# A change to a kernel

A Trainium2 kernel in raw Bass. Each change is traced through the code before it is run; then its result is given, and at the end why.

## The inputs

From the reference program:

~~~python
kernel_name = 'mk_xattn_ffn_d4_seqx_r8_7108c0'
~~~

The reference program's inputs, by name, type and shape:

~~~text
x: float32 [4, 512, 128]
ctx_1024: float32 [4, 77, 128]
mask_BxS2_bk0: bool [4, 77]
L0_xattn_Wq: float32 [128, 1024]
L0_xattn_Wk: float32 [128, 1024]
L0_xattn_Wv: float32 [128, 1024]
L0_xattn_Wo: float32 [1024, 128]
L0_xattn_bo: float32 [128]
L0_ffn_norm_weight: float32 [128]
L0_ffn_gate_weight: bfloat16 [8, 128]
L0_ffn_gate_bias: bfloat16 [8]
L0_ffn_mlp1_weight: bfloat16 [8, 256, 128]
L0_ffn_mlp1_bias: bfloat16 [8, 256]
L0_ffn_mlp2_weight: bfloat16 [8, 128, 128]
L0_ffn_mlp2_bias: bfloat16 [8, 128]
L1_xattn_wq_w: float32 [128, 128]
L1_xattn_wq_b: float32 [128]
L1_xattn_wk_w: float32 [128, 128]
L1_xattn_wk_b: float32 [128]
L1_xattn_wv_w: float32 [128, 128]
L1_xattn_wv_b: float32 [128]
L1_xattn_dense_w: float32 [128, 128]
L1_xattn_dense_b: float32 [128]
L1_ffn_Wr: float32 [128, 8]
L1_ffn_W1: float32 [8, 128, 512]
L1_ffn_W2: float32 [8, 512, 128]
L2_xattn_W: float32 [128, 256]
L2_xattn_b: float32 [128]
L2_ffn_W1: float32 [8, 128, 512]
L2_ffn_b1: float32 [8, 512]
L2_ffn_W2: float32 [8, 512, 128]
L2_ffn_b2: float32 [8, 128]
L3_xattn_W: float32 [128, 128]
L3_xattn_b: float32 [128]
L3_ffn_gate_w: float32 [8, 128]
L3_ffn_w1: float32 [8, 128, 128]
L3_ffn_w2: float32 [8, 128, 128]
L3_ffn_w3: float32 [8, 128, 128]
L3_ffn_w1s: float32 [1, 128, 128]
L3_ffn_w2s: float32 [1, 128, 128]
L3_ffn_w3s: float32 [1, 128, 128]
~~~

## The kernel

This version passes the check below. Parts that the changes do not touch are left out, as marked.

~~~python
import numpy as np
import concourse.bass as bass
from concourse import mybir
from contextlib import ExitStack
F32 = mybir.dt.float32
BF16 = mybir.dt.bfloat16
U8 = mybir.dt.uint8
U32 = mybir.dt.uint32
I32 = mybir.dt.int32
ALU = mybir.AluOpType
ACT = mybir.ActivationFunctionType
AXX = mybir.AxisListType.X
P = 128
B, SEQ, D = 4, 512, 128
G, J = B, SEQ // P
T = G * J
M = 77
H = 16
DH0, DH1 = 64, D // H
HM = H * M
NK = -(-HM // P)
CH = [min(P, HM - P * k) for k in range(NK)]
HEADS = [(0, 5), (5, 10), (10, 16)]
E = 8
F = 512
FC = F // P
CAP = T * P // E
LN_EPS = 1e-5
LIMIT, ALPHA = 7.0, 1.702
MASKED = -1e30
NU = 5 * J
STAGES = ["a0", "f0", "a1", "f1", "a2", "f2", "a3", "f3"]
HEADED = ["a0", "a1"]
SIGNALS = {k: [(s, G) for s in STAGES] for k in ("st", "mv", "ve", "rstd", "ln", "xt", "xte")}
SIGNALS |= {k: [(s, 3 * T) for s in HEADED] + [("a3", G)] for k in ("sc", "sub", "pt")}
SIGNALS |= {k: [(s, T) for s in HEADED] + [("a2", G), ("a3", G)] for k in ("out",)}
SIGNALS |= {k: [(s, T) for s in HEADED] for k in ("sm", "rs", "p")}
SIGNALS |= {"mx": [(s, 3 * T) for s in HEADED], "exp": [("a0", T), ("a1", T), ("a3", G)],
            "pte": [("a0", 4 * T), ("a1", 4 * T), ("a3", G)], "xb": [("a0", G), ("a1", G), ("a2", G)],
            "x": [("a0", T), ("f0", G), ("a1", T), ("a2", G), ("a3", T), ("f3", T)],
            "q": [("a1", G), ("a3", G)], "qe": [("a1", G), ("a3", G)],
            "lg": [("f0", G), ("f1", G), ("f3", G)], "lge": [("f0", G), ("f1", G), ("f3", G)],
            "gap": [("f0", G), ("f1", G), ("a3", G), ("f3", G)], "gexp": [("f0", G), ("f1", G), ("f3", G)],
            "acc": [("f0", E * G), ("f1", E * G), ("f2", E * G)],
            "h": [("f1", E * FC * G), ("f2", E * FC * G)],
            "dn": [("f0", E * G), ("f1", E * FC * G), ("f2", E * FC * G), ("f3", NU * G)],
            "up": [("f0", E * G), ("f1", E * FC * G), ("f2", E * FC * G), ("f3", NU * G)]}
SIGNALS |= {k: [("f0", G), ("f2", G)] for k in ("cs", "ct", "cte", "b2", "b2e")}
HORD = [0, 2, 4, 6, 1, 3, 5, 7, 8, 10, 12, 14, 9, 11, 13, 15]
class Steps:
    def __init__(self, eng, sem, base=0):
        self.eng, self.sem, self.base, self.n = eng, sem, base, 0
    def __call__(self, ins):
        self.n += 1
        ins.then_inc(self.sem, 1)
        self.eng.wait_ge(self.sem, self.base + self.n)
def build(nc, A, out):
    ctx = ExitStack()
    with ctx:
        def sb(name, shape, dt=F32):
            return ctx.enter_context(nc.sbuf_tensor(name, shape, dt))
        sems = {}
        def sem(name):
            stage, _, signal = name.partition("_")
            if stage in STAGES and signal in SIGNALS:
                name = signal
            if name not in sems:
                sems[name] = ctx.enter_context(nc.semaphore(name))
            return sems[name]
        def at(name, n):
            stage, _, signal = name.partition("_")
            base = 0
            for s, count in SIGNALS.get(signal, ()):
                if s == stage:
                    return sem(name), n + base
                base += count
            assert stage not in STAGES or signal not in SIGNALS, name
            return sem(name), n
        X = sb("X", [P, T, D])
        xn = sb("xn", [P, J, D])
        xnT = sb("xnT", [P, G, SEQ])
        grpT = sb("grpT", [P, J, P])
        queT = sb("queT", [P, J, P])
        ident = sb("ident", [P, P])
        identb = sb("identb", [P, P], BF16)
        ctxr = sb("ctxr", [M, B, D])
        ctxT = sb("ctxT", [P, B * M])
        prb = sb("prb", [P, 4, HM])
        prT = sb("prT", [P, 2, NK * P])
        R1 = sb("R1", [P, B * HM + B * NK * P])
        R2 = sb("R2", [P, B * HM + B * NK * P])
        R3 = sb("R3", [P, 2 * E * F])
        keys0 = R1[:, 0:B * HM].rearrange("p (b n) -> p b n", b=B)
        vals0 = R1[:, B * HM:].rearrange("p (b k n) -> p b k n", b=B, k=NK)
        keys1 = R2[:, 0:B * HM].rearrange("p (b n) -> p b n", b=B)
        vals1 = R2[:, B * HM:].rearrange("p (b k n) -> p b k n", b=B, k=NK)
        w1_l1 = R3[:, 0:E * F].rearrange("p (e n) -> p e n", e=E)
        w2_l1 = R3[:, E * F:].rearrange("p (e c n) -> p e c n", e=E, c=FC)
        w1_l2 = R1[:, 0:E * F].rearrange("p (e n) -> p e n", e=E)
        w2_l2 = R1[:, B * HM:B * HM + E * F].rearrange("p (e c n) -> p e c n", e=E, c=FC)
        w13_l3 = R2[:, 0:9 * 256].rearrange("p (e n) -> p e n", e=9)
        w2_l3 = R2[:, 9 * 256:9 * 384].rearrange("p (e n) -> p e n", e=9)
        wq = R3[:, 0:1024]
        wk = R3[:, 1024:2048]
        wv = R3[:, 2048:3072]
        wo = R3[:, 3072:4096].rearrange("p (c n) -> p c n", c=8)
        wqT = R3[:, 4096:5120].rearrange("p (c n) -> p c n", c=8)
        kT = R3[:, 5120:5120 + 8 * B * M].rearrange("p (c n) -> p c n", c=8)
        vT = prT[:, :, :].rearrange("p a n -> p (a n)")[:, 0:8 * B * M].rearrange("p (c n) -> p c n", c=8)
        vstage = R2[0:M, 0:B * H * D].rearrange("p (b h n) -> p b h n", b=B, h=H)
        prbf = prb[:, :, :].rearrange("p a n -> p (a n)")
        kvT1 = prbf[:, 0:2 * B * M].rearrange("p (a n) -> p a n", a=2)
        vblk = prbf[:, 640:640 + 2 * HM].rearrange("p (a n) -> p a n", a=2)
        csB = prbf[:, 3200:3200 + B * P].rearrange("p (b n) -> p b n", b=B)
        acc = prbf[:, 0:T * D].rearrange("p (t n) -> p t n", t=T)
        hid = prbf[:, 2048:2048 + 4 * SEQ].rearrange("p (a n) -> p a n", a=4)
        mlpg = prT[:, 0, 0:2 * SEQ].rearrange("p (a n) -> p a n", a=2)
        mlpl = prT[:, 1, 0:2 * SEQ].rearrange("p (a n) -> p a n", a=2)
        w4r = sb("w4r", [P, 4, D])
        w4T = sb("w4T", [P, 4, D])
        w3r = sb("w3r", [P, 3, D])
        w3T = sb("w3T", [P, 3, D])
        gw3r = sb("gw3r", [E, D])
        gw3T = sb("gw3T", [P, E])
        wr1 = sb("wr1", [P, E])
        gw0r = sb("gw0r", [E, D], BF16)
        gw0T = sb("gw0T", [P, E], BF16)
        m1r = prT[:, 1, 0:1024].bitcast(BF16).rearrange("p (e n) -> p e n", e=E)
        m1T = sb("m1T", [P, E * 2, P], BF16)
        m2r = prT[:, 0, 0:512].bitcast(BF16).rearrange("p (e n) -> p e n", e=E)
        m2T = sb("m2T", [P, E, P])
        m1br = sb("m1br", [E, 2 * P], BF16)
        m1bT = sb("m1bT", [P, 2, E])
        m2b = sb("m2b", [E, D], BF16)
        m2bf = sb("m2bf", [E, D])
        b1r = sb("b1r", [E * FC, P])
        b1T = sb("b1T", [P, E * FC])
        b2r = sb("b2r", [E, D])
        nwB = sb("nwB", [P, D])
        gbB = sb("gbB", [P, E], BF16)
        boB = sb("boB", [P, 3, D])
        cols = sb("cols", [P, 4])
        rowc = sb("rowc", [P, B, D])
        ypT = sb("ypT", [P, B * M])
        maskw = sb("maskw", [P, M], I32)
        maskf = sb("maskf", [P, B, M])
        blk = sb("blk", [P, H])
        lower = sb("lower", [P, P], BF16)
        onesb = sb("onesb", [P, P], BF16)
        iota = sb("iota", [P, E])
        nhalf = sb("nhalf", [P, J])
        pad = sb("pad", [P, 1])
        st = sb("st", [P, J, 6])
        mv = sb("mv", [P, J, 2])
        ve = sb("ve", [P, J])
        rstd = sb("rstd", [P, J])
        mx = sb("mx", [P, 2, H])
        sm = sb("sm", [P, 2, H])
        rs = sb("rs", [P, 2, H])
        csum = sb("csum", [P, B])
        C9 = sb("C9", [P, J, E + 1])
        C = sb("C", [P, T, E])
        cT = sb("cT", [E, J, P])
        lg = sb("lg", [P, J, E])
        lgb = sb("lgb", [P, J, E], BF16)
        m8 = sb("m8", [P, J, E])
        i8 = sb("i8", [P, J, E], U32)
        i8f = sb("i8f", [P, J, E])
        gs = sb("gs", [P, 8, J])
        gi = sb("gi", [P, J], I32)
        eq = sb("eq", [P, 2, J, E])
        oneh = sb("oneh", [P, J, E], BF16)
        seen = sb("seen", [P, J, E], BF16)
        seenf = sb("seenf", [P, E])
        nT = sb("nT", [P, G, SEQ], BF16)
        nTg = sb("nTg", [P, J, P], BF16)
        nrm = sb("nrm", [P, J, D], BF16)
        xc = sb("xc", [P, T, D], BF16)
        xcg = sb("xcg", [P, J, D], BF16)
        accb = sb("accb", [P, J, D], BF16)
        vwd = nc.dram_tensor("vwd", [B, M, H, D], F32, kind="Internal").ap()
        bank = [ctx.enter_context(nc.psum_tensor(f"bank{i}", [P, 512], F32)) for i in range(8)]
        def b4(i):
            return bank[i][:, :].rearrange("p (j n) -> p j n", j=4)
        def bb(i):
            return bank[i][:, :].bitcast(BF16).rearrange("p (j n) -> p j n", j=8)
        block = ctx.enter_context(nc.Block())
        J_CTX, J_WQ, J_K, J_A, J_V, J_VW = 0, 1, 3, 11, 27, 35
        J_W4 = J_VW + 16
        J_K1, J_V1 = J_W4 + 1, J_W4 + 2
        J_VB = J_V1 + 1
        J_W3 = J_VB + 3 * B
        J_SM = J_W3 + 1
        J_M1 = J_SM + 1
        J_M2 = J_M1 + 2
        J_SMB = J_M2 + 1
        J_ROW = J_SMB + 1
        J_YP = J_ROW + 1
        J_END = J_YP + 1
        @block.sync
        def _(sp):
            sp.dma_start(ctxr[:, :, :], A["ctx_1024"].rearrange("b m d -> m b d")).then_inc(sem("ld_ctx"), 16)
            sp.dma_start(wq, A["L0_xattn_Wq"]).then_inc(sem("ld_wq"), 16)
            sp.dma_start(wk, A["L0_xattn_Wk"]).then_inc(sem("ld_wk"), 16)
            sp.dma_start(X[:, :, :], A["x"].rearrange("b (j p) d -> p (b j) d", p=P)).then_inc(sem("ld_x"), 16)
            sp.dma_start(wv, A["L0_xattn_Wv"]).then_inc(sem("ld_wv"), 16)
            sp.dma_start(wo, A["L0_xattn_Wo"].rearrange("(c p) n -> p c n", p=P)).then_inc(sem("ld_wo"), 16)
            for n, w in enumerate(["wq_w", "wk_w", "wv_w", "dense_w"]):
                sp.dma_start(w4r[:, n, :], A["L1_xattn_" + w]).then_inc(sem("ld_w4"), 16)
            for n, w in enumerate(["L1_xattn_wq_b", "L1_xattn_wk_b", "L1_xattn_wv_b", "L3_xattn_b"]):
                sp.dma_start(cols[:, n:n + 1], A[w].rearrange("(p a) -> p a", a=1)).then_inc(sem("ld_cols"), 16)
            for n, w in enumerate(["L0_xattn_bo", "L1_xattn_dense_b", "L2_xattn_b"]):
                sp.dma_start(boB[:, n, :], A[w].rearrange("(a n) -> a n", a=1).partition_broadcast(P)
                             ).then_inc(sem("ld_bo"), 16)
            sp.dma_start(w3r[:, 0:2, :], A["L2_xattn_W"].rearrange("p (a n) -> p a n", a=2)).then_inc(sem("ld_w3"), 16)
            sp.dma_start(w3r[:, 2, :], A["L3_xattn_W"]).then_inc(sem("ld_w3"), 16)
            sp.dma_start(gw3r[:, :], A["L3_ffn_gate_w"]).then_inc(sem("ld_small"), 16)
            sp.dma_start(b1r[:, :], A["L2_ffn_b1"].rearrange("e (c p) -> (e c) p", p=P)).then_inc(sem("ld_small"), 16)
            sp.dma_start(gw0r[:, :], A["L0_ffn_gate_weight"]).then_inc(sem("ld_small"), 16)
            sp.dma_start(m1br[:, :], A["L0_ffn_mlp1_bias"]).then_inc(sem("ld_small"), 16)
            sp.dma_start(m2b[:, :], A["L0_ffn_mlp2_bias"]).then_inc(sem("ld_later"), 16)
            sp.dma_start(b2r[:, :], A["L2_ffn_b2"]).then_inc(sem("ld_later"), 16)
            sp.dma_start(wr1[:, :], A["L1_ffn_Wr"]).then_inc(sem("ld_later"), 16)
            sp.dma_start(nwB[:, :], A["L0_ffn_norm_weight"].rearrange("(a n) -> a n", a=1).partition_broadcast(P)
                         ).then_inc(sem("ld_later"), 16)
            sp.dma_start(gbB[:, :], A["L0_ffn_gate_bias"].rearrange("(a n) -> a n", a=1).partition_broadcast(P)
                         ).then_inc(sem("ld_later"), 16)
            sp.dma_start(maskw[:, :], A["mask_BxS2_bk0"].rearrange("(a n) -> a n", a=1).partition_broadcast(P)
                         ).then_inc(sem("ld_later"), 16)
            for b in range(B):
                sp.wait_ge(*at("prep_ev", J_VW + 4 * (b + 1)))
                sp.dma_start(vwd[b, :, :, :], vstage[:, b, :, :]).then_inc(sem("vw_out"), 16)
            sp.wait_ge(*at("vw_out", 16 * B))
            for b in range(B):
                for h in range(H):
                    r = h * M
                    while r < (h + 1) * M:
                        n = min((h + 1) * M, (r // P + 1) * P) - r
                        sp.dma_start(vals0[r % P:r % P + n, b, r // P, :], vwd[b, r - h * M:r - h * M + n, h, :]
                                     ).then_inc(sem("vw_in"), 16)
                        r += n
            sp.wait_ge(*at("prep_mm", J_VW + 16))
            sp.dma_start(m1r, A["L0_ffn_mlp1_weight"].rearrange("e (i two) h -> i e (two h)", two=2)
                         ).then_inc(sem("ld_m"), 16)
            sp.dma_start(m2r, A["L0_ffn_mlp2_weight"].rearrange("e h i -> h e i")).then_inc(sem("ld_m"), 16)
            sp.dma_start(w1_l1, A["L1_ffn_W1"].rearrange("e d f -> d e f")).then_inc(sem("ld_w1_l1"), 16)
            sp.dma_start(w2_l1, A["L1_ffn_W2"].rearrange("e (c p) n -> p e c n", p=P)).then_inc(sem("ld_w2_l1"), 16)
            sp.wait_ge(*at("a0_out", T))
            sp.dma_start(w1_l2, A["L2_ffn_W1"].rearrange("e d f -> d e f")).then_inc(sem("ld_w1_l2"), 16)
            sp.dma_start(w2_l2, A["L2_ffn_W2"].rearrange("e (c p) n -> p e c n", p=P)).then_inc(sem("ld_w2_l2"), 16)
            sp.wait_ge(*at("a1_out", T))
            for n, (w1, w3, w2) in enumerate([("w1", "w3", "w2"), ("w1s", "w3s", "w2s")]):
                e0, ne = (0, E) if n == 0 else (E, 1)
                sp.dma_start(w13_l3[:, e0:e0 + ne, 0:P], A["L3_ffn_" + w1].rearrange("e d n -> d e n")
                             ).then_inc(sem("ld_w_l3"), 16)
                sp.dma_start(w13_l3[:, e0:e0 + ne, P:2 * P], A["L3_ffn_" + w3].rearrange("e d n -> d e n")
                             ).then_inc(sem("ld_w_l3"), 16)
                sp.dma_start(w2_l3[:, e0:e0 + ne, :], A["L3_ffn_" + w2].rearrange("e d n -> d e n")
                             ).then_inc(sem("ld_w_l3"), 16)
            with sp.Fori(0, G) as g:
                sp.wait_ge(*at("f3_x", J * (g + 1)))
                sp.dma_start(out.rearrange("b (j p) d -> p b j d", p=P)[:, g, :, :], X[:, :, :].rearrange(
                    "p (b j) d -> p b j d", b=B)[:, g, :, :]).then_inc(sem("stored"), 16)
            sp.wait_ge(*at("stored", 16 * G))
        NPIECE = sum((((h + 1) * M - 1) // P) - (h * M // P) + 1 for h in range(H)) * B
        @block.gpsimd
        def _(pool):
            c = Steps(pool, sem("consts"))
            c(pool.memset(ident[:, :], 0.0))
            c(pool.affine_select(out=ident[:, :], in_=ident[:, :], compare_op=ALU.not_equal, fill=1.0,
                                 base=0, pattern=[[-1, P]], channel_multiplier=1))
            c(pool.tensor_copy(identb[:, :], ident[:, :]))
            c(pool.memset(nhalf[:, :], -0.5))
            c(pool.memset(blk[:, :], 1.0))
            c(pool.affine_select(out=blk[:, :], in_=blk[:, :], compare_op=ALU.is_ge, fill=0.0,
                                 base=0, pattern=[[-DH1, H]], channel_multiplier=1))
            c(pool.affine_select(out=blk[:, :], in_=blk[:, :], compare_op=ALU.is_ge, fill=0.0,
                                 base=DH1 - 1, pattern=[[DH1, H]], channel_multiplier=-1))
            c(pool.memset(onesb[:, :], 1.0))
            c(pool.affine_select(out=lower[:, :], in_=onesb[:, :], compare_op=ALU.is_gt, fill=0.0,
                                 base=0, pattern=[[1, P]], channel_multiplier=-1))
            c(pool.iota(i8[:, 0, :].bitcast(I32), pattern=[[1, E]], base=0, channel_multiplier=0))
            c(pool.tensor_copy(iota[:, :], i8[:, 0, :].bitcast(I32)))
            pool.wait_ge(*at("ld_later", 96))
            c(pool.tensor_copy(m2bf[:, :], m2b[:, :]))
            c(pool.tensor_copy(maskf[:, :, :].rearrange("p b m -> p (b m)"), maskw[:, :].bitcast(U8)))
            assert c.n == 13
            def pow_rstd(name, g):
                pool.wait_ge(*at(name + "_ve", g + 1))
                pool.tensor_tensor(rstd[:, :], ve[:, :], nhalf[:, :], ALU.pow).then_inc(sem(name + "_rstd"), 1)
            def attention(name, bias):
                def scale(g, j):
                    t = J * g + j
                    pool.wait_ge(*at(name + "_rs", t + 1))
                    pool.tensor_tensor(prb[:, j, :].rearrange("p (h m) -> p h m", h=H),
                                       prb[:, j, :].rearrange("p (h m) -> p h m", h=H),
                                       rs[:, j % 2, :].unsqueeze(2).to_broadcast([P, H, M]),
                                       ALU.mult).then_inc(sem(name + "_p"), 1)
                def group(g, first):
                    pow_rstd(name, g)
                    pool.wait_ge(*at(name + "_ln", g + 1))
                    pool.tensor_tensor(X4(g), X4(g), boB[:, bias, :].unsqueeze(1).to_broadcast([P, J, D]),
                                       ALU.add).then_inc(sem(name + "_xb"), 1)
                    for j in range(J):
                        if not (first and j == 0):
                            scale(*((g, j - 1) if j else (g - 1, J - 1)))
                group(0, True)
                with pool.Fori(1, G) as g:
                    group(g, False)
                scale(G - 1, J - 1)
            def X4(g):
                return X[:, :, :].rearrange("p (g j) d -> p g (j d)", g=G)[:, g, :].rearrange(
                    "p (j d) -> p j d", j=J)
            pool.wait_ge(*at("ld_bo", 48))
            attention("a0", 0)
            with pool.Fori(0, G) as g:
                pow_rstd("f0", g)
                pool.wait_ge(*at("f0_ms", g + 1))
                pool.tensor_tensor(gs[:, 1, :], gs[:, 0, :], nhalf[:, :], ALU.pow).then_inc(sem("f0_rms"), 1)
            with pool.Fori(0, G) as g:
                for e in range(E):
                    n = E * g + e
                    pool.wait_ge(*at("f0_gl", n + 1))
                    pool.wait_ge(*at("f0_sg", n + 1))
                    pool.tensor_tensor(hid[:, e % 2, :], hid[:, e % 2, :], hid[:, 2 + e % 2, :],
                                       ALU.mult).then_inc(sem("f0_act"), 1)
            attention("a1", 1)
            with pool.Fori(0, G) as g:
                pow_rstd("f1", g)
            with pool.Fori(0, G) as g:
                pow_rstd("a2", g)
                pool.wait_ge(*at("a2_ln", g + 1))
                pool.tensor_tensor(X4(g), X4(g), rowc[:, g, :].unsqueeze(1).to_broadcast([P, J, D]),
                                   ALU.add).then_inc(sem("a2_xb"), 1)
            with pool.Fori(0, G) as g:
                pow_rstd("f2", g)
            with pool.Fori(0, G) as g:
                pow_rstd("a3", g)
            with pool.Fori(0, G) as g:
                pow_rstd("f3", g)
        @block.tensor
        def _(pe):
            job = [0]
            def begin(n):
                assert n == job[0]
                if n >= 8:
                    pe.wait_ge(*at("prep_ev", n - 7))
                return n % 8
            def end(ins):
                ins.then_inc(sem("prep_mm"), 1)
                job[0] += 1
            def mm(o, l, r, start=True, stop=True):
                return pe.matmul(o, l, r, start=start, stop=stop)
            pe.wait_ge(*at("consts", 13))
            pe.wait_ge(*at("ld_ctx", 16))
            k = begin(J_CTX)
            for b in range(B):
                i = pe.transpose(bank[k][:, b * M:(b + 1) * M], ctxr[:, b, :], ident[0:M, 0:M])
            end(i)
            pe.wait_ge(*at("ld_wq", 16))
            for a in range(2):
                k = begin(J_WQ + a)
                for c in range(4):
# ... lines 364 to 439 left out
            def turn(name, g, src=xn, bk=7):
                pe.wait_ge(*at(name + "_ln", g + 1))
                pe.wait_ge(*at(name + "_xte", g))
                for j in range(J):
                    i = pe.transpose(b4(bk)[:, j, :], src[:, j, :], ident[:, :])
                i.then_inc(sem(name + "_xt"), 1)
            def attention(name, keys, vals, q_first):
                src = queT if q_first else grpT
                def scores(g, j, first):
                    t = J * g + j
                    for q, (h0, h1) in enumerate(HEADS):
                        if not (first and j == 0):
                            pe.wait_ge(*at(name + "_sub", 3 * t - 2 + q))
                        mm(bank[q][:, 0:(h1 - h0) * M], src[:, j, :], keys[:, g, h0 * M:h1 * M]
                           ).then_inc(sem(name + "_sc"), 1)
                def values(g, j, first):
                    t = J * g + j
                    pe.wait_ge(*at(name + "_p", t + 1))
                    for q in range(3):
                        if not first:
                            pe.wait_ge(*at(name + "_pte", 4 * t - 3 + (q if q < 2 else 3)))
                        for k in range(4 * q, min(4 * q + 4, NK)):
                            i = pe.transpose(b4(3 + q)[0:CH[k], k % 4, :], prb[:, j, k * P:k * P + CH[k]], ident[:, :])
# ... lines 463 to 471 left out
                def group(g, first):
                    turn(name, g)
                    if q_first:
# ... lines 475 to 477 left out
                        pe.wait_ge(*at(name + "_qe", g + 1))
                    else:
                        pe.wait_ge(*at(name + "_xte", g + 1))
                    for j in range(J):
                        scores(g, j, first)
                        if j >= 2:
                            values(g, j - 2, first and j == 2)
                        elif not first:
                            values(g - 1, j + 2, False)
# ... lines 487 to 491 left out
            def bias_rows(name, g, rows):
                pe.wait_ge(*at(name + "_cs", g + 1))
                pe.wait_ge(*at(name + "_cte", g))
                for j in range(J):
                    i = pe.transpose(b4(5)[0:E, j, :], eq[:, 0, j, :], ident[:, :])
                i.then_inc(sem(name + "_ct"), 1)
                pe.wait_ge(*at(name + "_cte", g + 1))
                pe.wait_ge(*at(name + "_b2e", g))
                for j in range(J):
                    i = mm(b4(4)[:, j, :], cT[:, j, :], rows[:, :])
                i.then_inc(sem(name + "_b2"), 1)
# ... lines 503 to 518 left out
            def f0_down(g, e):
                n = E * g + e
                pe.wait_ge(*at("f0_act", n + 1))
                if e >= 2:
                    pe.wait_ge(*at("f0_acc", n - 1))
                else:
                    pe.wait_ge(*at("f0_acc", E * g))
                for j in range(J):
                    i = mm(b4(4 + e % 2)[:, j, :], hid[:, e % 2, j * P:(j + 1) * P], m2T[:, e, :])
                i.then_inc(sem("f0_dn"), 1)
            with pe.Fori(0, G) as g:
                for e in range(E):
                    n = E * g + e
                    if e >= 2:
                        pe.wait_ge(*at("f0_gb", n - 1))
                        pe.wait_ge(*at("f0_lb", n - 1))
                    else:
                        pe.wait_ge(*at("f0_gb", E * g))
                        pe.wait_ge(*at("f0_lb", E * g))
                    mm(bank[e % 2][:, :], m1T[:, 2 * e, :], nT[:, g, :])
                    mm(bank[2 + e % 2][:, :], m1T[:, 2 * e + 1, :], nT[:, g, :]).then_inc(sem("f0_up"), 1)
# ... lines 540 to 545 left out
            with pe.Fori(0, G) as g:
# ... lines 547 to 552 left out
                pe.wait_ge(*at("f1_oneh", g + 1))
                pe.wait_ge(*at("f1_rke", g))
                for j in range(J):
                    o = bank[5][:, j * E:(j + 1) * E]
                    mm(o, lower[:, :], oneh[:, j, :], True, False)
                    i = mm(o, onesb[:, :], seen[:, j, :], False, True)
                i.then_inc(sem("f1_rk"), 1)
            pe.wait_ge(*at("f1_rke", G))
            def moe(name, w1, w2):
                def down(g, u):
                    n = E * FC * g + u
                    e, c = u // FC, u % FC
                    pe.wait_ge(*at(name + "_h", n + 1))
                    if c == 0:
                        pe.wait_ge(*at(name + "_acc", E * g + e - 1 if e >= 2 else E * g))
                    for j in range(J):
                        i = pe.matmul(b4(4 + e % 2)[:, j, :], hid[:, u % 4, j * P:(j + 1) * P], w2[:, e, c, :],
                                      start=(c == 0 and j == 0), stop=(c == FC - 1), skip_group_check=True)
                    i.then_inc(sem(name + "_dn"), 1)
                with pe.Fori(0, G) as g:
                    for u in range(E * FC):
                        n = E * FC * g + u
                        pe.wait_ge(*at(name + "_h", n - 3 if u >= 4 else E * FC * g))
                        mm(bank[u % 4][:, :], w1[:, u // FC, (u % FC) * P:(u % FC + 1) * P], xnT[:, g, :]
                           ).then_inc(sem(name + "_up"), 1)
# ... lines 578 to 623 left out
            with pe.Fori(0, G) as g:
# ... lines 625 to 630 left out
                def up(u):
                    j, pr = u // 5, u % 5
                    ne = 2 if pr < 4 else 1
                    n = NU * g + u
                    pe.wait_ge(*at("f3_prod", n - 1 if u >= 2 else NU * g))
                    for a in range(ne):
                        i = pe.matmul(bank[u % 2][:, a * 256:(a + 1) * 256], grpT[:, j, :],
                                      w13_l3[:, 2 * pr + a, :], start=True, stop=True)
                    i.then_inc(sem("f3_up"), 1)
                def back(u):
                    j, pr = u // 5, u % 5
                    ne = 2 if pr < 4 else 1
                    n = NU * g + u
                    pe.wait_ge(*at("f3_prod", n + 1))
                    pe.wait_ge(*at("f3_hte", n - 1 if u >= 2 else NU * g))
                    for a in range(ne):
                        i = pe.transpose(b4(2 + u % 2)[:, a, :], hid[:, u % 2, a * P:(a + 1) * P], ident[:, :])
                    i.then_inc(sem("f3_ht"), 1)
                def down(u):
                    j, pr = u // 5, u % 5
                    ne = 2 if pr < 4 else 1
                    n = NU * g + u
                    pe.wait_ge(*at("f3_hte", n + 1))
                    if pr == 0:
                        pe.wait_ge(*at("f3_x", J * g + j - 1 if j >= 2 else J * g))
                    for a in range(ne):
                        i = mm(bank[4 + j % 2][:, 0:D], hid[:, 2 + u % 2, a * P:(a + 1) * P],
                               w2_l3[:, 2 * pr + a, :], pr == 0 and a == 0, pr == 4)
                    i.then_inc(sem("f3_dn"), 1)
                for u in range(NU + 2):
# ... lines 661 to 667 left out
        def _(act):
            job = [0]
            def ready(n):
                assert n == job[0], (n, job)
                job[0] += 1
                act.wait_ge(*at("prep_mm", n + 1))
                return n % 8
            def ev(o, i, scale=1.0, inc=True):
                x = act.activation(o, i, ACT.Copy, scale=scale)
                if inc:
                    x.then_inc(sem("prep_ev"), 1)
# ... lines 679 to 707 left out
            for b in range(B):
                for q in range(3):
                    k = ready(J_VB + 3 * b + q)
                    if q < 2:
                        ev(vals1[:, b, 4 * q:4 * q + 4, :], b4(k))
                    else:
                        ev(vals1[:, b, 8, :], b4(k)[:, 0, :], inc=False)
                        ev(vals1[0:CH[9], b, 9, :], b4(k)[0:CH[9], 1, :])
# ... lines 716 to 733 left out
            def turned(name, g, dst, flat=True):
                act.wait_ge(*at(name + "_xt", g + 1))
                act.activation(dst, bank[7][:, :], ACT.Copy).then_inc(sem(name + "_xte"), 1)
            def attention(name, q_first):
                def exps(g, j):
                    t = J * g + j
                    act.wait_ge(*at(name + "_sub", 3 * t + 3))
                    act.activation(prb[:, j, :], prb[:, j, :], ACT.Exp).then_inc(sem(name + "_exp"), 1)
                def evac(g, j, first):
# ... lines 743 to 745 left out
                    for q in range(3):
                        act.wait_ge(*at(name + "_pt", 3 * t + q + 1))
                        if q < 2:
                            act.activation(prT[:, j % 2, 4 * q * P:(4 * q + 4) * P], bank[3 + q][:, :], ACT.Copy
                                           ).then_inc(sem(name + "_pte"), 1)
                        else:
                            act.activation(prT[:, j % 2, 8 * P:9 * P], b4(5)[:, 0, :], ACT.Copy
                                           ).then_inc(sem(name + "_pte"), 1)
                            act.activation(prT[0:CH[9], j % 2, 9 * P:10 * P], b4(5)[0:CH[9], 1, :], ACT.Copy
                                           ).then_inc(sem(name + "_pte"), 1)
                def group(g, first):
                    act.wait_ge(*at(name + ("_q" if q_first else "_sc"), g if q_first else 3 * J * g))
                    turned(name, g, grpT[:, :, :].rearrange("p j n -> p (j n)"))
                    if q_first:
# ... lines 760 to 785 left out
            with act.Fori(0, G) as g:
                for e in range(E):
                    n = E * g + e
                    act.wait_ge(*at("f0_gb", n + 1))
                    act.wait_ge(*at("f0_act", n - 1 if e >= 2 else E * g))
                    act.activation(hid[:, 2 + e % 2, :], mlpg[:, e % 2, :], ACT.Sigmoid, scale=ALPHA
                                   ).then_inc(sem("f0_sg"), 1)
            attention("a1", True)
            def gates_exp(name, g):
                act.wait_ge(*at(name + "_gap", g + 1))
                act.activation(lg[:, :, :], lg[:, :, :], ACT.Exp).then_inc(sem(name + "_gexp"), 1)
            with act.Fori(0, G) as g:
                act.wait_ge(*at("f1_xt", g + 1))
# ... lines 799 to 802 left out
            def moe(name, biased):
                with act.Fori(0, G) as g:
                    for u in range(E * FC):
                        n = E * FC * g + u
                        act.wait_ge(*at(name + "_up", n + 1))
                        act.wait_ge(*at(name + "_dn", n - 3 if u >= 4 else E * FC * g))
                        act.activation(hid[:, u % 4, :], bank[u % 4][:, :], ACT.Relu,
                                       bias=b1T[:, u:u + 1] if biased else 0.0).then_inc(sem(name + "_h"), 1)
            moe("f1", False)
            with act.Fori(0, G) as g:
# ... lines 813 to 832 left out
            with act.Fori(0, G) as g:
# ... lines 834 to 837 left out
                def silu(u):
                    j, pr = u // 5, u % 5
                    ne = 2 if pr < 4 else 1
                    act.wait_ge(*at("f3_up", NU * g + u + 1))
                    act.wait_ge(*at("f3_prod", NU * g + u - 1 if u >= 2 else NU * g))
                    for a in range(ne):
                        i = act.activation(mlpg[:, u % 2, a * P:(a + 1) * P], bank[u % 2][:, a * 256:a * 256 + P],
                                           ACT.Silu, scale=C9[:, j, 2 * pr + a:2 * pr + a + 1])
                    i.then_inc(sem("f3_silu"), 1)
                def hte(u):
                    j, pr = u // 5, u % 5
                    ne = 2 if pr < 4 else 1
                    act.wait_ge(*at("f3_ht", NU * g + u + 1))
                    act.wait_ge(*at("f3_dn", NU * g + u - 1 if u >= 2 else NU * g))
                    act.activation(hid[:, 2 + u % 2, 0:ne * P], bank[2 + u % 2][:, 0:ne * P], ACT.Copy
                                   ).then_inc(sem("f3_hte"), 1)
                for u in range(NU + 1):
                    if u < NU:
# ... lines 856 to 859 left out
        def _(dve):
            def bc3(ap, shape, ax):
                return ap.unsqueeze(ax).to_broadcast(shape)
            def take_wait():
                dve.memset(pad[:, :], 0.0)
            def copy_at(o, i):
                return dve.tensor_scalar(o, i, 1.0, None, ALU.mult)
            dve.wait_ge(*at("consts", 13))
            dve.wait_ge(*at("prep_ev", J_CTX + 1))
# ... lines 869 to 876 left out
            def by_head(o, src, b):
                return dve.tensor_tensor(o.rearrange("p (h m) -> p h m", h=H),
                                         bc3(src[:, b * M:(b + 1) * M], [P, H, M], 1),
                                         bc3(blk[:, :], [P, H, M], 2), ALU.mult)
# ... lines 881 to 912 left out
            def attention(name, wait_x):
# ... lines 914 to 928 left out
                def add(g, j):
                    t = J * g + j
                    dve.wait_ge(*at(name + "_out", t + 1))
                    if j == 0:
                        dve.wait_ge(*at(name + "_xb", g + 1))
                    dve.tensor_tensor(X[:, t, :], bank[6][:, 0:D], X[:, t, :], ALU.add).then_inc(sem(name + "_x"), 1)
                def sums(g, j, first):
                    t = J * g + j
                    dve.wait_ge(*at(name + "_exp", t + 1))
                    dve.tensor_reduce(sm[:, j % 2, :], prb[:, j, :].rearrange("p (h m) -> p h m", h=H),
                                      AXX, ALU.add).then_inc(sem(name + "_sm"), 1)
                    dve.wait_ge(*at(name + "_sm", t + 1))
                    if not (first and j < 2):
                        dve.wait_ge(*at(name + "_p", t - 1))
                    dve.reciprocal(rs[:, j % 2, :], sm[:, j % 2, :]).then_inc(sem(name + "_rs"), 1)
                def group(g, first):
                    norm(name, g, wait_x)
                    for j in range(J):
                        soft(g, j, first)
                        if j == 3:
                            add(g, 0)
                        elif not first:
                            add(g - 1, j + 1)
                        if j:
                            sums(g, j - 1, first)
                        elif not first:
                            sums(g - 1, J - 1, False)
# ... lines 956 to 963 left out
            def bias_add(name, g, dst):
                dve.wait_ge(*at(name + "_b2", g + 1))
                if name == "f0":
                    copy_at(dst, b4(4)).then_inc(sem(name + "_b2e"), 1)
                else:
                    dve.tensor_tensor(dst, b4(4), dst, ALU.add).then_inc(sem(name + "_b2e"), 1)
            def grp(tile, g):
                return tile.rearrange("p (g j) d -> p g (j d)", g=G)[:, g, :].rearrange("p (j d) -> p j d", j=J)
            dve.wait_ge(*at("ld_later", 96))
            K = 13
            with dve.Fori(0, G) as g:
# ... lines 975 to 992 left out
                c(dve.tensor_tensor(lgb[:, :, :], bank[6][:, 0:J * E].rearrange("p (j e) -> p j e", j=J),
                                    bc3(gbB[:, :], [P, J, E], 1), ALU.add))
                dve.tensor_copy(lg[:, :, :], lgb[:, :, :]).then_inc(sem("f0_lge"), 1)
                dve.wait_ge(*at("f0_lge", g + 1))
                take_wait()
                for j in range(J):
                    i = dve.max(m8[:, j, :], lg[:, j, :])
                c(i)
                dve.tensor_tensor(gs[:, 2, :], m8[:, :, 1], m8[:, :, 0], ALU.subtract).then_inc(sem("f0_gap"), 1)
                take_wait()
                for j in range(J):
                    i = dve.max_index(i8[:, j, :], m8[:, j, :], lg[:, j, :])
                c(i)
                c(dve.tensor_copy(i8f[:, :, :], i8[:, :, :]))
# ... lines 1007 to 1019 left out
                copy_at(eq[:, 0, :, :], grp(C[:, :, :], g)).then_inc(sem("f0_cs"), 1)
                bias_add("f0", g, grp(acc, g))
            dve.wait_ge(*at("f0_b2e", G))
            def accumulate(name, g, e, n, dst, upto):
                dve.wait_ge(*at(name + "_dn", upto))
                dve.wait_ge(*at(name + "_acc", n))
                for j in range(J):
                    i = dve.scalar_tensor_tensor(dst[:, J * g + j, :], b4(4 + e % 2)[:, j, :], C[:, J * g + j, e:e + 1],
                                                 dst[:, J * g + j, :], ALU.mult, ALU.add)
                i.then_inc(sem(name + "_acc"), 1)
            with dve.Fori(0, G) as g:
                for e in range(E):
                    n = E * g + e
                    s = e % 2
                    dve.wait_ge(*at("f0_up", n + 1))
                    dve.wait_ge(*at("f0_sg", n - 1 if e >= 2 else E * g))
                    dve.wait_ge(*at("f0_gl", n))
                    dve.tensor_scalar(mlpg[:, s, :], bank[s][:, :], m1bT[:, 0, e:e + 1], LIMIT, ALU.add, ALU.min
                                      ).then_inc(sem("f0_gb"), 1)
                    dve.tensor_scalar(mlpl[:, s, :], bank[2 + s][:, :], m1bT[:, 1, e:e + 1], -LIMIT, ALU.add, ALU.max
                                      ).then_inc(sem("f0_lb"), 1)
                    dve.wait_ge(*at("f0_lb", n + 1))
                    dve.tensor_scalar(mlpl[:, s, :], mlpl[:, s, :], LIMIT, 1.0, ALU.min, ALU.add
                                      ).then_inc(sem("f0_l1"), 1)
                    dve.wait_ge(*at("f0_l1", n + 1))
                    dve.wait_ge(*at("f0_dn", n - 1 if e >= 2 else E * g))
                    dve.tensor_tensor(hid[:, s, :], mlpl[:, s, :], mlpg[:, s, :], ALU.mult).then_inc(sem("f0_gl"), 1)
                    if e:
                        accumulate("f0", g, e - 1, n - 1, acc, n)
                accumulate("f0", g, E - 1, E * g + E - 1, acc, E * g + E)
                dve.wait_ge(*at("f0_acc", E * (g + 1)))
                c = Steps(dve, sem("f0_fin"), 2 * g)
                c(copy_at(accb[:, :, :], grp(acc, g)))
                c(dve.tensor_tensor(accb[:, :, :], accb[:, :, :], grp(xc[:, :, :], g), ALU.add))
                dve.tensor_tensor(grp(X[:, :, :], g), accb[:, :, :], grp(X[:, :, :], g), ALU.add
# ... lines 1055 to 1059 left out
            with dve.Fori(0, G) as g:
                norm("f1", g, lambda g: dve.wait_ge(*at("a1_x", T)))
                dve.wait_ge(*at("f1_lg", g + 1))
                c = Steps(dve, sem("f1_c"), K1 * g)
                dve.tensor_copy(lg[:, :, :], bank[6][:, 0:J * E].rearrange("p (j e) -> p j e", j=J)
                                ).then_inc(sem("f1_lge"), 1)
                dve.wait_ge(*at("f1_lge", g + 1))
                take_wait()
                for j in range(J):
                    i = dve.max(m8[:, j, :], lg[:, j, :])
                c(i)
                dve.tensor_tensor(lg[:, :, :], lg[:, :, :], bc3(m8[:, :, 0], [P, J, E], 2), ALU.subtract
                                  ).then_inc(sem("f1_gap"), 1)
                dve.wait_ge(*at("f1_gexp", g + 1))
                c(dve.tensor_reduce(gs[:, 0, :], lg[:, :, :], AXX, ALU.add))
                c(dve.reciprocal(gs[:, 1, :], gs[:, 0, :]))
                c(dve.tensor_tensor(lg[:, :, :], lg[:, :, :], bc3(gs[:, 1, :], [P, J, E], 2), ALU.mult))
                take_wait()
                for j in range(J):
                    i = dve.max(m8[:, j, :], lg[:, j, :])
                c(i)
                take_wait()
                for j in range(J):
                    i = dve.max_index(i8[:, j, :], m8[:, j, :], lg[:, j, :])
                c(i)
                c(dve.tensor_copy(i8f[:, :, 0], i8[:, :, 0]))
                c(dve.tensor_tensor(eq[:, 0, :, :], bc3(iota[:, :], [P, J, E], 1),
                                    bc3(i8f[:, :, 0], [P, J, E], 2), ALU.is_equal))
                dve.wait_ge(*at("f1_rk", g))
                dve.tensor_copy(oneh[:, :, :], eq[:, 0, :, :])
                for j in range(J):
# ... lines 1091 to 1096 left out
                dve.wait_ge(*at("f1_oneh", g + 1))
                dve.wait_ge(*at("f1_rk", g + 1))
                dve.tensor_scalar(eq[:, 0, :, :], bank[5][:, 0:J * E].rearrange("p (j e) -> p j e", j=J), float(CAP),
                                  None, ALU.is_lt).then_inc(sem("f1_rke"), 1)
                dve.wait_ge(*at("f1_rke", g + 1))
                c(dve.tensor_tensor(grp(C[:, :, :], g), eq[:, 0, :, :], eq[:, 1, :, :], ALU.mult))
                assert c.n == K1
            def moe(name):
                with dve.Fori(0, G) as g:
                    for e in range(E):
                        accumulate(name, g, e, E * g + e, X, E * FC * g + FC * (e + 1))
# ... lines 1108 to 1168 left out
            with dve.Fori(0, G) as g:
                norm("f3", g, lambda g: dve.wait_ge(*at("a3_x", T)))
                dve.wait_ge(*at("f3_lg", g + 1))
                c = Steps(dve, sem("f3_ch"), K3 * g)
                dve.tensor_copy(lg[:, :, :], bank[6][:, 0:J * E].rearrange("p (j e) -> p j e", j=J)
                                ).then_inc(sem("f3_lge"), 1)
                dve.wait_ge(*at("f3_lge", g + 1))
                take_wait()
                for j in range(J):
                    i = dve.max(m8[:, j, :], lg[:, j, :])
                c(i)
                dve.tensor_tensor(lg[:, :, :], lg[:, :, :], bc3(m8[:, :, 0], [P, J, E], 2), ALU.subtract
                                  ).then_inc(sem("f3_gap"), 1)
                dve.wait_ge(*at("f3_gexp", g + 1))
                c(dve.tensor_reduce(gs[:, 0, :], lg[:, :, :], AXX, ALU.add))
                c(dve.reciprocal(gs[:, 1, :], gs[:, 0, :]))
                c(dve.tensor_tensor(lg[:, :, :], lg[:, :, :], bc3(gs[:, 1, :], [P, J, E], 2), ALU.mult))
                take_wait()
                for j in range(J):
                    i = dve.max(m8[:, j, :], lg[:, j, :])
                c(i)
                take_wait()
                for j in range(J):
                    i = dve.max_index(i8[:, j, :], m8[:, j, :], lg[:, j, :])
                c(i)
                c(dve.tensor_copy(i8f[:, :, 0:2], i8[:, :, 0:2]))
# ... lines 1195 to 1200 left out
                dve.memset(C9[:, :, E:E + 1], 1.0)
                dve.tensor_tensor(C9[:, :, 0:E], eq[:, 0, :, :], lg[:, :, :], ALU.mult).then_inc(sem("f3_c"), 1)
                dve.wait_ge(*at("f3_c", g + 1))
                for u in range(NU + 3):
                    if u < NU:
                        j, pr = u // 5, u % 5
                        ne = 2 if pr < 4 else 1
                        dve.wait_ge(*at("f3_silu", NU * g + u + 1))
                        dve.wait_ge(*at("f3_ht", NU * g + u - 1 if u >= 2 else NU * g))
                        for a in range(ne):
                            i = dve.scalar_tensor_tensor(hid[:, u % 2, a * P:(a + 1) * P],
                                                         bank[u % 2][:, a * 256 + P:(a + 1) * 256],
                                                         C9[:, j, 2 * pr + a:2 * pr + a + 1],
                                                         mlpg[:, u % 2, a * P:(a + 1) * P], ALU.mult, ALU.mult)
                        i.then_inc(sem("f3_prod"), 1)
                    if u >= 7 and (u - 7) % 5 == 0:
                        j = (u - 7) // 5
                        dve.wait_ge(*at("f3_dn", NU * g + 5 * (j + 1)))
# ... lines 1219 to 1221 left out
_INS = ['x', 'ctx_1024', 'mask_BxS2_bk0', 'L0_xattn_Wq', 'L0_xattn_Wk', 'L0_xattn_Wv', 'L0_xattn_Wo', 'L0_xattn_bo',
# ... lines 1223 to 1227 left out
def kernel(**inputs):
# ... lines 1229 to 1232 left out
    for name in _INS:
# ... lines 1234 to 1237 left out
        args[name] = nc.dram_tensor("in_" + name, a.shape, mybir.dt.from_np(a.dtype), kind="ExternalInput").ap()
    out = nc.dram_tensor("out_0", (B, SEQ, D), F32, kind="ExternalOutput").ap()
    build(nc, args, out)
    r = _run(nc, [arrays], core_ids=[0])
    return r.results[0]["out_0"]
~~~

## The check

Each version is built for the chip and then run in the instruction-level simulator with its race detector on. The run must end, and the outputs must be finite and agree with the reference within bounds. A version can fail by a data race, a semaphore race, a deadlock, NaN or inf, wrong values, a read of memory that it has not written, or a refusal by the build. The simulator fills memory that was never written with NaN and refuses most reads of bytes that still belong to an earlier tile. The race detector takes semaphore waits and drains, with what follows from them, as order. Queue order serves between TensorE's matmuls and transposes, except in the row-tile case below; on another engine it does not order a compute instruction's write after an earlier compute instruction's read, whatever the distance. It also counts as data races, when nothing orders them, two engines on one PSUM bank and 32-partition quadrant, reads included; two matmuls from different row tiles of one tiling mode into one bank and quadrant; and two Pool instructions in which different Q7 cores both read or both write the same 16 partitions, the cores being counted from each operand's start partition. A wait on an engine's compute instruction covers its earlier compute instructions. Most reads of SBUF or PSUM bytes last written under another tensor's name are refused, padding included.

## Change 1, to the kernel above

~~~diff
--- before.py
+++ after.py
@@ -47,6 +47,8 @@
             "up": [("f0", E * G), ("f1", E * FC * G), ("f2", E * FC * G), ("f3", NU * G)]}
 SIGNALS |= {k: [("f0", G), ("f2", G)] for k in ("cs", "ct", "cte", "b2", "b2e")}
 HORD = [0, 2, 4, 6, 1, 3, 5, 7, 8, 10, 12, 14, 9, 11, 13, 15]
+FROM_ONE = ["acc", "dn", "h", "lg", "lge", "cte", "b2", "b2e", "f0_act", "f0_gb", "f0_lb", "f0_sg", "f0_gl",
+            "f1_rk", "f1_rke", "f3_prod", "f3_hte", "f3_ht"]
 class Steps:
     def __init__(self, eng, sem, base=0):
         self.eng, self.sem, self.base, self.n = eng, sem, base, 0
@@ -69,13 +71,13 @@
             return sems[name]
         def at(name, n):
             stage, _, signal = name.partition("_")
-            base = 0
-            for s, count in SIGNALS.get(signal, ()):
+            base = 1 if name in FROM_ONE or (stage in STAGES and signal in FROM_ONE) else 0
+            for s, count in SIGNALS.get(signal, ()) if stage in STAGES else ():
                 if s == stage:
                     return sem(name), n + base
                 base += count
             assert stage not in STAGES or signal not in SIGNALS, name
-            return sem(name), n
+            return sem(name), n + base
         X = sb("X", [P, T, D])
         xn = sb("xn", [P, J, D])
         xnT = sb("xnT", [P, G, SEQ])
@@ -265,6 +267,8 @@
         NPIECE = sum((((h + 1) * M - 1) // P) - (h * M // P) + 1 for h in range(H)) * B
         @block.gpsimd
         def _(pool):
+            for name in FROM_ONE:
+                pool.sem_inc(sem(name), 1)
             c = Steps(pool, sem("consts"))
             c(pool.memset(ident[:, :], 0.0))
             c(pool.affine_select(out=ident[:, :], in_=ident[:, :], compare_op=ALU.not_equal, fill=1.0,
~~~

### Trace

1. The hunks in order.
   - Hunk 1 adds the list `FROM_ONE`: 18 names, of which eight are shared signals (`acc`, `dn`, `h`, `lg`, `lge`, `cte`, `b2`, `b2e`) and ten are full names such as `f0_act` and `f3_ht`.
   - Hunk 2 alters `at`: the base starts at 1 for these names, the loop over `SIGNALS` runs only for a stage in `STAGES`, and the last return gives `n + base`.
   - Hunk 3 adds 18 `pool.sem_inc(sem(name), 1)` at the head of the Pool stream.
   - No buffer, bank or shape changes.

2. Does each name reach the same semaphore in both places? `sem("acc")` partitions to stage "acc", which is not in `STAGES`, so the key is "acc". `sem("f0_acc")` has stage "f0" and signal "acc", which is in `SIGNALS`, so its key is also "acc". `sem("f0_act")` has signal "act", absent from `SIGNALS`, so the key stays "f0_act", as in the increment `.then_inc(sem("f0_act"), 1)`. All 18 agree, and no name is incremented twice.

3. Does `at` shift exactly these? `at("f0_acc", 0)` gives 0 + 1 = 1. `at("f1_acc", 0)` gives 1 + 32 = 33, and `at("f2_acc", 0)` gives 65. `at("f3_dn", 1)` gives 1 + 32 + 128 + 128 + 1 = 290. `at("f0_act", 1)` finds an empty tuple and returns 2. `at("f3_hte", 0)` returns 1.

4. Does the changed last return hurt other names? `at("ld_x", 16)` has signal "x", which is in `SIGNALS`. With the old loop the base would have summed to 16 + 4 + 16 + 4 + 16 + 16 = 72, and `n + base` would then give 88, a wait that never ends. The new `if stage in STAGES else ()` skips the loop, so the value is 16. `prep_ev`, `consts`, `ld_later` and `vw_out` have base 0 likewise. This suspicion closes on that conditional.

5. Are there waits that bypass `at`? `Steps` waits on `self.base + self.n` directly. Its printed semaphores are `consts`, `f0_fin`, `f1_c` and `f3_ch`, none of them in the list. Every other printed wait on a listed name has the form `wait_ge(*at(...))`. Left-out lines may hold others and are not guessed at.

6. Counts by hand for `acc`. Pool makes it 1. In f0, `accumulate("f0", 0, 0, 0, acc, 1)` waits acc >= 1 and dn >= 2; dn is 1 from Pool plus one from `f0_down`. It then raises acc to 2. In a middle trip, g = 2 and e = 3 give n = 19, so acc >= 20 is needed and 1 + 19 = 20 is present. The last f0 trip ends with `at("f0_acc", 32)` = 33, and 1 + 32 = 33. PE with e = 2, n = 2 waits `at("f0_acc", 1)` = 2, which means one accumulation done, the same meaning as before. No threshold has lost an increment.

7. Counts for `h`. PE at g = 0, u = 4 waits `at("f1_h", 1)` = 2, so one Relu must have completed. For u = 0 it waits 1, which Pool's increment supplies. For f2, `at("f2_h", 0)` = 1 + 128 = 129 is reached after all of f1. `f3_prod` with u = 2, g = 0 gives 2, one product done. The meanings hold.

8. Can different increments meet one wait? Each such semaphore now has a Pool increment beside those of PE, ACT or DVE, or, for `f0_act`, beside Pool's own. If DVE raised acc before Pool did, acc >= 2 would be ambiguous. PE opens with `pe.wait_ge(*at("consts", 13))` and DVE with the same wait. The 13 `consts` steps come after the `sem_inc` loop in the Pool stream, and here a wait on these Pool compute instructions covers the `sem_inc`s ahead of them. ACT's `ready` waits on `prep_mm`, which PE raises only after `consts`, and the prep jobs precede its stages. Pool's own waits on `f0_gl` and `f0_sg` follow in its stream. All are ordered after the added increments.

9. Is `sem_inc` by Pool itself sound? The Trainium skill's PSUM page warns that a sequencer-only increment is no completion signal for engine work ahead of it. Here nothing precedes it and no data rides on it; it only offsets a count. Could it deadlock? The loop waits on nothing, so each former wait for 0, now for 1, is met at once.

10. Limits: the largest printed count is `dn`, 32 + 128 + 128 + 80 = 368, now 369. The semaphore set is unchanged, since all 18 were already in use; only the place of first creation moves for some. The limit on semaphores is not approached further.

11. Weighing: no fault was found. The riskiest new access is Pool's increment of semaphores also raised by DVE, ACT and PE; the `consts` wait of 13 closes it. Remaining doubt lies in the left-out waits and in the builder's acceptance of `sem_inc`. The forecast is a pass.

Verdict before the run: it passes the check (chance of passing: 86 in 100).

### Result

The version passed the check.

## Why change 1 passed

A near version deadlocked:

~~~text
DeadlockException: Deadlock detected!
simulate(): machine quiescent with 19 timeline(s) still parked — deadlock:
  core 0 I-282: parked on SemWait { wait: SyncWait { sync_type: semaphore, id: 144, ant_name: Some("ve"), wait_mode: sem_ge_imm, wait_value: Some(1), wait_reg: None }, receive_overhead_ns: 35 }
  core 0 I-3287: parked on SemWait { wait: SyncWait { sync_type: semaphore, id: 113, ant_name: Some("vw_out"), wait_mode: sem_ge_imm, wait_value: Some(104), wait_reg: None }, receive_overhead_ns: 4 }
[cut]
~~~

From that version to this one:

~~~diff
--- before.py
+++ after.py
@@ -73,5 +73,5 @@
             stage, _, signal = name.partition("_")
             base = 1 if name in FROM_ONE or (stage in STAGES and signal in FROM_ONE) else 0
-            for s, count in SIGNALS.get(signal, ()):
+            for s, count in SIGNALS.get(signal, ()) if stage in STAGES else ():
                 if s == stage:
                     return sem(name), n + base
~~~

The easiest break is the changed last line of `at`, `return sem(name), n + base`. Before, that line returned plain `n`, so it did not matter that the loop had summed counts for a name whose second part happens to be a signal.

`vw_out` is such a name: stage "vw", signal "out". Its list gives 16 + 16 + 4 + 4 = 40. The near version loops `for s, count in SIGNALS.get(signal, ()):` whatever the stage, so `at("vw_out", 16 * B)` asks for 64 + 40 = 104. That is the message's `wait_value: Some(104)`. Only four DMAs raise it by 16 each, 64 in all, so the wait never ends. The parked `ve` wait for 1 is likely Pool's, in `pow_rstd` of a0, held up behind such waits; the printed lines do not show which.

Here `if stage in STAGES else ()` empties the loop for "vw", leaving base 0 and the wait at 64. A wait's threshold must be a count that the increments reach.

The offset of one is matched by `pool.sem_inc(sem(name), 1)`. It stands before the `consts` steps for which PE and DVE wait, so no listed wait can be met by a different increment.

On a chip. No chip run of this version is shown, and a pass in the simulator leaves that open.

The trace in hindsight. The forecast was right. Step 4 decided it: it found that the conditional alone keeps unstaged names at base 0, using `ld_x` (16 + 72 = 88) and naming `vw_out`; the near run shows the same fault on `vw_out`, 104 against 64.

Step 10 is false in "the largest printed count is `dn`": `vw_in` gets 25 pieces for each of 4 batches, 100 DMAs of 16, so 1600, and `up` equals `dn` at 368. Among the listed names `dn` is largest, 369 with the offset.

Steps 5 and 8 rested partly on left-out waits. The pass settles those for the simulator, and step 11's doubt whether the builder accepts `sem_inc`.

To carry over. When a helper that computes semaphore thresholds starts returning a base it used to discard, run it by hand for names outside its table whose suffix matches a table key, and compare each threshold with the increments that exist.
